# Reordered Vector-engine work in the last attention step and a three-stage software pipeline for the final layer norm

A Trainium2 kernel in raw Bass, reviewed for correctness before it was run.

## The reference

~~~python
import numpy as np
import jax
import jax.numpy as jnp
def _softmax(x, axis=-1):
    return jax.nn.softmax(x, axis=axis)
def _gelu(x):
    return jax.nn.gelu(x, approximate=True)
def _silu(x):
    return jax.nn.silu(x)
def _sigmoid(x):
    return jax.nn.sigmoid(x)
def _layernorm(x, axis=-1, eps=1e-05):
    m = jnp.mean(x, axis=axis, keepdims=True)
    v = jnp.var(x, axis=axis, keepdims=True)
    return (x - m) / jnp.sqrt(v + eps)
def _scatter_add(tgt, idx, src, axis=0):
    return tgt.at[idx].add(src)
def _segment_sum(src, seg, n):
    return jax.ops.segment_sum(src, seg, n)
kernel_name = 'mk_seq_postln_d1_jaxref_r8_02b1c3'
def setup_inputs(seed: int=0):
    np.random.seed(seed)
    _w = jnp.asarray
    def _L0_attn_setup():
        import jax, jax.numpy as jnp
        import numpy as np
        B, S, D = (1, 256, 512)
        H = 32
        QL = 192
        KVL = 64
        DN = 128
        DR = 64
        DV = 128
        BASE = 10000.0
        FACTOR = 40.0
        BFAST, BSLOW = (32.0, 1.0)
        OLD_CTX = 4096.0
        MSCALE = 1.0
        def _yarn_inv_freq():
            freqs = 1.0 / BASE ** (jnp.arange(0, DR, 2, dtype=jnp.float32) / DR)
            wavelengths = 2.0 * jnp.pi / freqs
            ramp = jnp.clip((wavelengths / OLD_CTX - BSLOW) / (BFAST - BSLOW), 0.0, 1.0)
            scale = 1.0 - ramp + ramp * FACTOR
            return (freqs / scale, MSCALE)
        def _apply_rope(x, inv_freq, mscale):
            seq = x.shape[-2]
            pos = jnp.arange(seq, dtype=jnp.float32)
            f = jnp.concatenate([pos[:, None] * inv_freq[None, :]] * 2, axis=-1)
            cos = jnp.cos(f) * mscale
            sin = jnp.sin(f) * mscale
            half = DR // 2
            x1, x2 = (x[..., :half], x[..., half:])
            c1, c2 = (cos[:, :half], cos[:, half:])
            s2 = sin[:, half:]
            return jnp.concatenate([x1 * c1 - x2 * s2, x1 * s2 + x2 * c2], axis=-1)
        key = jax.random.key(seed)
        ks = jax.random.split(key, 10)
        def glorot(k, shape):
            lim = np.sqrt(6.0 / (shape[0] + shape[1])).astype(np.float32)
            return jax.random.uniform(k, shape, jnp.float32, -lim, lim)
        return {'hidden_states': jax.random.normal(ks[0], (B, S, D), jnp.float32), 'w_q_down': glorot(ks[1], (D, QL)), 'w_q_up_nope': glorot(ks[2], (QL, H * DN)), 'w_q_up_rope': glorot(ks[3], (QL, H * DR)), 'w_kv_down': glorot(ks[4], (D, KVL)), 'w_k_rope': glorot(ks[5], (D, DR)), 'w_uk': glorot(ks[6], (H * DN, KVL)), 'w_uv': glorot(ks[7], (H * DV, KVL)), 'w_out': glorot(ks[8], (H * DV, D))}
    _L0_attn_in = _L0_attn_setup()
    def _L0_ffn_setup():
        import jax, jax.numpy as jnp
        import numpy as np
        R = 16
        NUM_EXPERTS = 8
        TOP_K = 2
        LORA_ALPHA = 32
        SCALING = LORA_ALPHA / R
        key = jax.random.key(seed)
        ks = jax.random.split(key, 6)
        d_in, d_out = (512, 512)
        x = jax.random.normal(ks[0], (4, 256, d_in), dtype=jnp.float32)
        W_base = jax.random.normal(ks[1], (d_out, d_in), dtype=jnp.float32) * 0.02
        b_base = jax.random.normal(ks[2], (d_out,), dtype=jnp.float32) * 0.02
        W_router = jax.random.normal(ks[3], (NUM_EXPERTS, d_in), dtype=jnp.float32) * 0.01
        A = jax.random.normal(ks[4], (NUM_EXPERTS, R, d_in), dtype=jnp.float32) * 0.02
        B = jax.random.normal(ks[5], (NUM_EXPERTS, d_out, R), dtype=jnp.float32) * 0.02
        return {'x': x, 'W_base': W_base, 'b_base': b_base, 'W_router': W_router, 'A': A, 'B': B}
    _L0_ffn_in = _L0_ffn_setup()
    _d = {'L0_attn_hidden_states': _L0_attn_in['hidden_states'], 'L0_attn_w_q_down': _L0_attn_in['w_q_down'], 'L0_attn_w_q_up_nope': _L0_attn_in['w_q_up_nope'], 'L0_attn_w_q_up_rope': _L0_attn_in['w_q_up_rope'], 'L0_attn_w_kv_down': _L0_attn_in['w_kv_down'], 'L0_attn_w_k_rope': _L0_attn_in['w_k_rope'], 'L0_attn_w_uk': _L0_attn_in['w_uk'], 'L0_attn_w_uv': _L0_attn_in['w_uv'], 'L0_attn_w_out': _L0_attn_in['w_out'], 'L0_ffn_W_base': _L0_ffn_in['W_base'], 'L0_ffn_b_base': _L0_ffn_in['b_base'], 'L0_ffn_W_router': _L0_ffn_in['W_router'], 'L0_ffn_A': _L0_ffn_in['A'], 'L0_ffn_B': _L0_ffn_in['B']}
    _x0 = _d['L0_attn_hidden_states']
    _d['L0_attn_hidden_states'] = jax.random.normal(jax.random.fold_in(jax.random.key(seed), 1), (1, 1024, 512), dtype=_x0.dtype)
    del _x0
    return _d
def reference(L0_attn_hidden_states, L0_attn_w_q_down, L0_attn_w_q_up_nope, L0_attn_w_q_up_rope, L0_attn_w_kv_down, L0_attn_w_k_rope, L0_attn_w_uk, L0_attn_w_uv, L0_attn_w_out, L0_ffn_W_base, L0_ffn_b_base, L0_ffn_W_router, L0_ffn_A, L0_ffn_B):
    def _L0_attn_ref(hidden_states, w_q_down, w_q_up_nope, w_q_up_rope, w_kv_down, w_k_rope, w_uk, w_uv, w_out):
        import jax, jax.numpy as jnp
        import numpy as np
        B, S, D = (1, 256, 512)
        H = 32
        QL = 192
        KVL = 64
        DN = 128
        DR = 64
        DV = 128
        BASE = 10000.0
        FACTOR = 40.0
        BFAST, BSLOW = (32.0, 1.0)
        OLD_CTX = 4096.0
        MSCALE = 1.0
        def _yarn_inv_freq():
            freqs = 1.0 / BASE ** (jnp.arange(0, DR, 2, dtype=jnp.float32) / DR)
            wavelengths = 2.0 * jnp.pi / freqs
            ramp = jnp.clip((wavelengths / OLD_CTX - BSLOW) / (BFAST - BSLOW), 0.0, 1.0)
            scale = 1.0 - ramp + ramp * FACTOR
            return (freqs / scale, MSCALE)
        def _apply_rope(x, inv_freq, mscale):
            seq = x.shape[-2]
            pos = jnp.arange(seq, dtype=jnp.float32)
            f = jnp.concatenate([pos[:, None] * inv_freq[None, :]] * 2, axis=-1)
            cos = jnp.cos(f) * mscale
            sin = jnp.sin(f) * mscale
            half = DR // 2
            x1, x2 = (x[..., :half], x[..., half:])
            c1, c2 = (cos[:, :half], cos[:, half:])
            s2 = sin[:, half:]
            return jnp.concatenate([x1 * c1 - x2 * s2, x1 * s2 + x2 * c2], axis=-1)
        b, s, _ = hidden_states.shape
        c_q = hidden_states @ w_q_down
        q_nope = (c_q @ w_q_up_nope).reshape(b, s, H, DN).transpose(0, 2, 1, 3)
        q_rope = (c_q @ w_q_up_rope).reshape(b, s, H, DR).transpose(0, 2, 1, 3)
        c_kv = hidden_states @ w_kv_down
        k_rope = (hidden_states @ w_k_rope)[:, None]
        inv_freq, mscale = _yarn_inv_freq()
        q_rope = _apply_rope(q_rope, inv_freq, mscale)
        k_rope = _apply_rope(k_rope, inv_freq, mscale)
        wuk = w_uk.reshape(H, DN, KVL)
        q_lat = jnp.einsum('bhsd,hdr->bhsr', q_nope, wuk)
        scores = jnp.einsum('bhsr,btr->bhst', q_lat, c_kv) + jnp.einsum('bhsd,btd->bhst', q_rope, k_rope[:, 0])
        scores = scores / jnp.sqrt(jnp.float32(DN + DR))
        causal = jnp.tril(jnp.ones((s, s), dtype=bool))
        scores = jnp.where(causal, scores, jnp.finfo(scores.dtype).min)
        probs = jax.nn.softmax(scores, axis=-1)
        out_lat = jnp.einsum('bhst,btr->bhsr', probs, c_kv)
        wuv = w_uv.reshape(H, DV, KVL)
        out = jnp.einsum('bhsr,hdr->bhsd', out_lat, wuv)
        out = out.transpose(0, 2, 1, 3).reshape(b, s, H * DV)
        return out @ w_out
    def _L0_ffn_ref(x, W_base, b_base, W_router, A, B):
        import jax, jax.numpy as jnp
        import numpy as np
        R = 16
        NUM_EXPERTS = 8
        TOP_K = 2
        LORA_ALPHA = 32
        SCALING = LORA_ALPHA / R
        orig_shape = x.shape
        d_in = x.shape[-1]
        x_flat = x.reshape(-1, d_in)
        logits = x_flat @ W_router.T
        probs = jax.nn.softmax(logits, axis=-1)
        topk_probs, topk_idx = jax.lax.top_k(probs, TOP_K)
        topk_probs = topk_probs / jnp.sum(topk_probs, axis=-1, keepdims=True)
        onehot = jax.nn.one_hot(topk_idx, NUM_EXPERTS, dtype=x.dtype)
        combine = jnp.einsum('nk,nke->ne', topk_probs, onehot)
        h = jnp.einsum('nd,erd->ner', x_flat, A)
        hw = h * combine[:, :, None]
        expert_out = jnp.einsum('ner,eor->no', hw, B) * SCALING
        base_out = x_flat @ W_base.T + b_base
        out = base_out + expert_out
        return out.reshape(*orig_shape[:-1], W_base.shape[0])
    x = L0_attn_hidden_states
    x = _layernorm(x + _L0_attn_ref(x, L0_attn_w_q_down, L0_attn_w_q_up_nope, L0_attn_w_q_up_rope, L0_attn_w_kv_down, L0_attn_w_k_rope, L0_attn_w_uk, L0_attn_w_uv, L0_attn_w_out), axis=-1)
    x = _layernorm(x + _L0_ffn_ref(x, L0_ffn_W_base, L0_ffn_b_base, L0_ffn_W_router, L0_ffn_A, L0_ffn_B), axis=-1)
    return x
_drawn_inputs = setup_inputs
def setup_inputs(seed=0):
    import zlib
    import numpy as np
    out = dict(_drawn_inputs(seed))
    spreads = {}
    factors = {'L0_attn_w_q_down': 5.36,
     'L0_attn_w_q_up_nope': 8.0,
     'L0_attn_w_q_up_rope': 5.65,
     'L0_attn_w_k_rope': 5.573,
     'L0_attn_w_uk': 8.0,
     'L0_ffn_b_base': 3.244}
    for name, (base, spread) in spreads.items():
        noise = np.random.default_rng([zlib.crc32(name.encode()), seed]).standard_normal(out[name].shape)
        drawn = base * np.exp(spread * noise) if base else spread * noise
        out[name] = jnp.asarray(drawn.astype(out[name].dtype))
    for name, factor in factors.items():
        out[name] = (out[name] * factor).astype(out[name].dtype)
    return out
~~~

## The kernel before

This version passed the check below.

Parts that the change does not touch are left out, as marked.

~~~python
from contextlib import ExitStack
import concourse.bass as bass
from concourse import mybir
F32 = mybir.dt.float32
F32R = mybir.dt.float32r
BF16 = mybir.dt.bfloat16
ALU = mybir.AluOpType
ACT = mybir.ActivationFunctionType
AX_X = mybir.AxisListType.X
P = 128
S = 1024
D = 512
H = 32
QL = 192
R = 64
DN = 128
PAIRS = H // 2
T = S // P
KD = D // P
BANK = 512
NE, RANK = 8, 16
LORA_SCALE = 32 / RANK
EPS = 1e-5
SCALE = float(1.0 / (DN + R) ** 0.5)
ROW_W = [S - P * j for j in range(T)]
ROW_AT = [sum(ROW_W[:j]) for j in range(T)]
HEAD_COLS = sum(ROW_W)
CHUNKS = [(0,), (1, 2), (3, 4), (5, 6, 7)]
EARLY_ROWS = 5
EXP_B = {(0, 3): 0, (0, 7): 1, (1, 4): 2, (1, 7): 3}
CHUNK_OF = [c for j in range(T) for c in range(len(CHUNKS)) if j in CHUNKS[c]]
Z_AT, A_AT, B_AT, ST_W = 0, 128, 256, 384
UNF = 16
BANKS = 6
PRE = [f"cq{part}_{c}" for part in (1, 2) for c in range(2)] + ["m", "ka_0", "kb_1", "kz"] \
# ... lines 36 to 63 left out
STEPS = PAIRS + 2
STEADY = 2
LOOP = (STEADY + 1, PAIRS - 3)
# ... lines 67 to 87 left out
PLAN, ALL_READS = plan()
GROWTH = {who: sum(reader(u) == who for u in step_uses(STEADY)) for who in ("row", "act", "dve")}
# ... lines 90 to 111 left out
def build(nc, xT, xres, wq_down, wk, qw, ow, tables, ident, ident16, mask16, rank_tab, ffn_w, bias, out):
    with ExitStack() as ctx:
        def sb(name, shape, dt=F32):
            return ctx.enter_context(nc.sbuf_tensor(name, shape, dt))
        def ps(name, shape, dt=F32):
            return ctx.enter_context(nc.psum_tensor(name, shape, dt))
        def sem(name):
            return ctx.enter_context(nc.semaphore(name))
# ... lines 120 to 154 left out
        max_dram = nc.dram_tensor("max_rows", (2, S), F32, kind="Internal").ap()
        inv_dram = nc.dram_tensor("inv_rows", (2, S), F32, kind="Internal").ap()
# ... lines 157 to 169 left out
        HW = NE * RANK + NE
# ... lines 171 to 180 left out
        small = [carve(T * NE).rearrange("p (i e) -> p i e", e=NE) for _ in range(8)]
        thin = [carve(T) for _ in range(10)]
        stats = carve(T * 6).rearrange("p (i n) -> p i n", i=T)
        moments = carve(T * 2).rearrange("p (i n) -> p i n", i=T)
        eps_sb = carve(1)
        base_hi = key_hi[:, :, :].rearrange("p a s -> p (a s)").rearrange("p (k n) -> p k n", k=KD)
        base_lo = key_lo[:, :, :].rearrange("p a s -> p (a s)").rearrange("p (k n) -> p k n", k=KD)
        x1T_hi = [t[:, :, :].rearrange("p a s -> p (a s)")[:, i * D:(i + 1) * D].rearrange("p (k t) -> p k t", k=KD)
                  for t in (q_hi, q_lo) for i in range(T // 2)]
        x1T_lo = [t[:, i * D:(i + 1) * D].rearrange("p (k t) -> p k t", k=KD)
                  for t in (c1_hi, c1_lo, c2_hh, att_hi) for i in range(2)]
        up_hi, up_lo = n_hi[:, :], n_lo[:, :]
        hT_hi, hT_lo = att_lo[:, :], c2_lo[:, :]
        hw = carve(T * P).rearrange("p (i n) -> p i n", i=T)
        res = carve(T * D).rearrange("p (i n) -> p i n", i=T)
        assert at[0] <= 4 * HEAD_COLS
        qnT = [qw_sb[:, h * 256:(h + 1) * 256] for h in range(2)]
        wuk = [qw_sb[:, 512 + h * R:512 + (h + 1) * R] for h in range(2)]
        wr1 = qw_sb[:, 640:896]
        wr2 = qw_sb[:, 896:1152]
        wuv = [ow_sb[:, h * R:(h + 1) * R] for h in range(2)]
        wout = [ow_sb[:, 128 + h * D:128 + (h + 1) * D] for h in range(2)]
        def rot_cols(t):
            return t.rearrange("p (a b) -> p a b", b=192)[:, :, 0:128]
        def lat_cols(t):
            return t.rearrange("p (a b) -> p a b", b=192)[:, :, 128:192]
        ld_x = [sem(f"ld_x{k}") for k in range(KD)]
        keys_swapped = sem("keys_swapped")
        ld_k = sem("ld_k")
        ld_tab = sem("ld_tab")
        ld_id = sem("ld_id")
        ld_y = sem("ld_y")
        ld_qw = sem("ld_qw")
        ld_ow = sem("ld_ow")
        ld_base = sem("ld_base")
        ld_ffn = sem("ld_ffn")
        max_written = sem("max_written")
        max_loaded = [sem("max_loaded_a"), sem("max_loaded_b")]
        inv_written = sem("inv_written")
        inv_loaded = sem("inv_loaded")
        job_done = sem("job_done")
        dve_read = sem("dve_read")
        act_read = sem("act_read")
        row_done = sem("row_done")
        row_copied = sem("row_copied")
        row_maxed = sem("row_maxed")
        centred = sem("centred")
        exped = sem("exped")
        summed = sem("summed")
        inv_ready = sem("inv_ready")
        att_done = sem("att_done")
        first_half_done = sem("first_half_done")
        att_scaled = sem("att_scaled")
        att_hi_set = sem("att_hi_set")
        att_lo_set = sem("att_lo_set")
        n_hi_set = sem("n_hi_set")
        c_hi_set = sem("c_hi_set")
        rot_set = sem("rot_set")
        fused_set = sem("fused_set")
        qk_hi_set = sem("qk_hi_set")
        qk_lo_set = sem("qk_lo_set")
        st_rot_hi = sem("st_rot_hi")
        st_rot_lo = sem("st_rot_lo")
        st_lat_hi = sem("st_lat_hi")
        st_lat_lo = sem("st_lat_lo")
        y_set = sem("y_set")
        kz_turned = sem("kz_turned")
        last_summed = sem("last_summed")
        moments_set = sem("moments_set")
        mean_linked = sem("mean_linked")
        spread_ready = sem("spread_ready")
        x1_set = sem("x1_set")
        x1_turned = sem("x1_turned")
        x1T_set = sem("x1T_set")
        hr_done = sem("hr_done")
        hr_set = sem("hr_set")
        logits_centred = sem("logits_centred")
        logits_exped = sem("logits_exped")
        hw_set = sem("hw_set")
        hw_turned = sem("hw_turned")
        hT_hi_set = sem("hT_hi_set")
        hT_lo_set = sem("hT_lo_set")
        w_hi_set = sem("w_hi_set")
        w_lo_set = sem("w_lo_set")
        x1T_hi_set = sem("x1T_hi_set")
        x1T_lo_set = sem("x1T_lo_set")
        ff_done = sem("ff_done")
        x1b_set = sem("x1b_set")
        var_ready = sem("var_ready")
        sd_ready = sem("sd_ready")
        norm_ready = sem("norm_ready")
        res_set = sem("res_set")
        out_written = sem("out_written")
        read_by = {"row": row_maxed, "act": act_read, "dve": dve_read}
        def run_steps(eng, step):
            for g in range(LOOP[0]):
                step(g, g % 2)
            with eng.Fori(LOOP[0], LOOP[1], 2) as g:
                step(g, LOOP[0] % 2)
                step(g + 1, 1 - LOOP[0] % 2)
            for g in range(LOOP[1], PAIRS):
                step(g, g % 2)
        ff_banks = [att_ps[:, 0, :], att_ps[:, 1, :]] + [bank_ps[:, n, :] for n in (0, 1, 2, 3, 4, 5)]
        assert [Use(PAIRS + 1, f"o_{i}").bank for i in range(T)] == [0, 1, 2, 3, 4, 5, 0, 1]
        def parts(g):
            if not isinstance(g, int):
                return True, True, True
            return g + 1 < PAIRS, g >= 1, g >= 2
        block = ctx.enter_context(nc.Block())
        @block.sync
        def _(sp):
            for k in range(KD):
                sp.dma_start(wqd_sb[:, k, :], wq_down[:, k, :]).then_inc(ld_x[k], 16)
                sp.dma_start(xT_sb[:, k, :], xT[:, k, :]).then_inc(ld_x[k], 16)
            sp.dma_start(qw_sb[:, :], qw[0, :, :]).then_inc(ld_qw, 16)
            sp.dma_start(wk_sb, wk).then_inc(ld_k, 16)
            sp.dma_start(cos_sin[:, :, :], tables).then_inc(ld_tab, 16)
            sp.dma_start(id32[:, :], ident).then_inc(ld_id, 16)
            sp.dma_start(id16[:, :], ident16).then_inc(ld_id, 16)
            sp.dma_start(causal16[:, :], mask16).then_inc(ld_id, 16)
            sp.dma_start(ow_sb[:, :], ow[0, :, :]).then_inc(ld_ow, 16)
            for hl, (keys, split) in enumerate(((key_hi, qk_hi_set), (key_lo, qk_lo_set))):
                sp.wait_ge(split, 2)
                for c in range(2):
                    for half in range(2):
                        src, dst = slice(R * half, R * half + R), slice(R * (1 - half), R * (1 - half) + R)
                        cols = slice(c * BANK, (c + 1) * BANK)
                        sp.dma_start(keys[dst, 1 - c, cols].bitcast(F32), keys[src, c, cols].bitcast(F32)).then_inc(keys_swapped, 16)
            sp.dma_start(y[:, :, :], xres.rearrange("(i p) d -> p i d", p=P)).then_inc(ld_y, 16)
            def values_of(*targets):
                return [t if isinstance(t, int) else sp.to_reg(t) for t in targets]
            def maxima(g, h):
                reduced, written, used = values_of(Use(g, f"t{'ab'[h]}_1").read,
                                                   (2 * g + h + 1) * UNF, (2 * g + h - 1) * T)
                sp.wait_ge(dve_read, reduced)
                sp.dma_start(max_dram[h, :].rearrange("(p i) -> p i", i=T), max_col[:, h, :]).then_inc(max_written, 16)
                sp.wait_ge(max_written, written)
                if not isinstance(g, int) or g > 0:
                    sp.wait_ge(centred, used)
                sp.dma_start(maxes[:, h, :], max_dram[h:h + 1, :].partition_broadcast(P).rearrange("p a s -> p (a s)")
                             ).then_inc(max_loaded[h], 16)
            def inverses(g):
                ready0, ready1, written, split = values_of(2 * g - 1, 2 * g, g * (2 * UNF), g - 1)
                sp.wait_ge(inv_ready, ready0)
                sp.dma_start(inv_dram[0, :].rearrange("(p i) -> p i", i=T), inv_col[:, 0, :]).then_inc(inv_written, 16)
                sp.wait_ge(inv_ready, ready1)
                sp.dma_start(inv_dram[1, :].rearrange("(p i) -> p i", i=T), inv_col[:, 1, :]).then_inc(inv_written, 16)
                if not isinstance(g, int) or g > 1:
                    sp.wait_ge(att_lo_set, split)
                sp.wait_ge(inv_written, written)
                for h in range(2):
                    sp.dma_start(att[R * h:R * h + R, :],
                                 inv_dram[h:h + 1, :].partition_broadcast(R).rearrange("p a s -> p (a s)")
                                 ).then_inc(inv_loaded, 16)
            def step(g, par):
                queries, vals, _ = parts(g)
                if queries:
                    sp.wait_ge(st_lat_lo, g + 1)
                    sp.wait_ge(st_rot_hi, 2 * g + 2)
                    sp.wait_ge(st_rot_lo, 2 * g + 2)
                    src = qw[g + 1, :, :] if isinstance(g, int) else qw[bass.ds(g + 1, 1), :, :].rearrange("a p n -> p (a n)")
                    sp.dma_start(qw_sb[:, :], src).then_inc(ld_qw, 16)
                maxima(g, 0)
                maxima(g, 1)
                if vals:
                    inverses(g)
                    sp.wait_ge(n_hi_set, g)
                    src = ow[g, :, :] if isinstance(g, int) else ow[bass.ds(g, 1), :, :].rearrange("a p n -> p (a n)")
                    sp.dma_start(ow_sb[:, :], src).then_inc(ld_ow, 16)
            run_steps(sp, step)
            sp.wait_ge(att_done, PAIRS - 1)
            sp.wait_ge(summed, 2 * T * (PAIRS - 1))
            n = KD * D + KD * HW + D
            for k in range(KD):
# ... lines 355 to 359 left out
            for i in range(T):
                sp.wait_ge(res_set, i + 1)
                sp.dma_start(out[i * P:(i + 1) * P, :], res[:, i, :]).then_inc(out_written, 16)
            sp.wait_ge(out_written, 16 * T)
        @block.tensor
        def _(pe):
# ... lines 366 to 561 left out
            def base(i):
# ... lines 563 to 566 left out
                for k in range(KD):
                    hi, lo = x1T_hi[i][:, k, :], x1T_lo[i][:, k, :]
                    pe.matmul(ff_banks[i], hi, base_hi[:, k, :], start=(k == 0), stop=False)
                    pe.matmul(ff_banks[i], hi, base_lo[:, k, :], start=False, stop=False)
                    pe.matmul(ff_banks[i], lo, base_hi[:, k, :], start=False, stop=False)
            def lora_up(i):
                pe.wait_ge(hT_lo_set, i // 4 + 1)
                tokens = slice(i * P, (i + 1) * P)
                pe.matmul(ff_banks[i], hT_hi[:, tokens], up_hi, start=False, stop=False)
                pe.matmul(ff_banks[i], hT_hi[:, tokens], up_lo, start=False, stop=False)
                pe.matmul(ff_banks[i], hT_lo[:, tokens], up_hi, start=False, stop=True).then_inc(ff_done, 1)
            pe.wait_ge(ld_ffn, 3 * UNF)
            pe.wait_ge(w_lo_set, 1)
# ... lines 580 to 602 left out
        def _(act):
# ... lines 604 to 711 left out
            for i in range(T):
                act.wait_ge(moments_set, i + 1)
                act.activation(thin[0][:, i:i + 1], moments[:, i, 1:2], ACT.Sqrt, bias=eps_sb).then_inc(spread_ready, 1)
                if i >= 3:
                    copy_x1(i - 3)
# ... lines 717 to 726 left out
            def apply_norm(i):
                act.wait_ge(norm_ready, i + 1)
                act.activation(res[:, i, :], res[:, i, :], ACT.Identity, scale=thin[9][:, i:i + 1],
                               bias=thin[2][:, i:i + 1]).then_inc(res_set, 1)
            for i in range(T):
                act.wait_ge(var_ready, i + 1)
                act.activation(thin[8][:, i:i + 1], moments[:, i, 1:2], ACT.Sqrt, bias=eps_sb).then_inc(sd_ready, 1)
                if i > 0:
                    apply_norm(i - 1)
            apply_norm(T - 1)
        @block.gpsimd
        def _(pool):
# ... lines 739 to 750 left out
            def queries(n):
                for c in range(2):
                    for h in range(2):
# ... lines 754 to 758 left out
                        rot = slice(R * (1 - h), R * (1 - h) + R)
                        pool.tensor_tensor(fused[rot, h, :], fused[rot, h, :], turned[rot, :], ALU.add
                                           ).then_inc(fused_set, 1)
                    pool.wait_ge(fused_set, 4 * n + 2 * c + 4)
# ... lines 763 to 767 left out
            def sum_head(head, h, slot, prev):
# ... lines 769 to 771 left out
                for j in range(1, T):
# ... lines 773 to 775 left out
                    before = row(slot, 0)[:, P:] if j == 1 else acc[:, P * j:]
                    pool.tensor_tensor(acc[:, P * j:], before, row(slot, j), ALU.add).then_inc(summed, 1)
                    if j == 1:
                        pool.tensor_copy(acc[:, 0:P], row(slot, 0)[:, 0:P]).then_inc(summed, 1)
# ... lines 780 to 806 left out
            for i in range(T):
                pool.wait_ge(x1_set, i + 1)
                pool.tensor_tensor(res[:, i, :], y[:, i, :], bias_sb, ALU.add).then_inc(x1b_set, 1)
        @block.vector
        def _(dve):
# ... lines 812 to 823 left out
            def rotate(n, step_g, c, between=None):
                cols = slice(c * BANK, (c + 1) * BANK)
                o = job(step_g, f"fz_{c}")
                dve.wait_ge(fused_set, 4 * n + 2 * c + 2)
                dve.tensor_tensor(turned[:, :], o, cos_sin[:, 1, cols], ALU.mult).then_inc(dve_read, 1)
                for h in range(2):
                    if between:
# ... lines 831 to 833 left out
                    dve.wait_ge(qk_lo_set, 4 * n + 2 * c + h + 1)
                    dve.tensor_tensor(fused[rot, h, :], o[rot, :], cos_sin[rot, 0, cols], ALU.mult
                                      ).then_inc(rot_set, 1)
            def split(n, hi, lo, cols, before):
                for h in range(2):
                    rot = slice(R * (1 - h), R * (1 - h) + R)
                    dve.wait_ge(rot_set, before + h + 1)
                    dve.tensor_tensor(fused[rot, h, :], fused[rot, h, :], turned[rot, :], ALU.add
                                      ).then_inc(fused_set, 1)
                for h in range(2):
# ... lines 844 to 850 left out
            def keys():
                for c in range(2):
                    rot = slice(R * (1 - c), R * (1 - c) + R)
                    o = job(None, f"k{'ab'[c]}_{c}")
                    dve.tensor_tensor(fused[rot, c, :], o[rot, :], cos_sin[rot, 0, c * BANK:(c + 1) * BANK], ALU.mult
                                      ).then_inc(rot_set, 1)
                o = job(None, "kz")
                for c in range(2):
                    rot = slice(R * (1 - c), R * (1 - c) + R)
                    ins = dve.tensor_tensor(turned[rot, :], o[rot, :], cos_sin[rot, 1, c * BANK:(c + 1) * BANK], ALU.mult)
                    ins.then_inc(kz_turned if c == 0 else dve_read, 1)
                dve.wait_ge(kz_turned, 1)
                dve.wait_ge(dve_read, Use(None, "kz").read)
                split(0, key_hi, key_lo, [slice(0, BANK), slice(BANK, S)], 0)
            def max_row(g, h, j, slot):
# ... lines 866 to 878 left out
                dve.tensor_tensor(after, before, fresh, ALU.max).then_inc(row_maxed, 1)
            def centre_row(head, h, j, slot):
                if j == 0:
                    dve.wait_ge(max_loaded[h], (head + 2 - h) * (UNF // 2))
                    dve.wait_ge(row_copied, (head + 1) * T)
                r = row(slot, j)
                dve.tensor_tensor(r, r, maxes[:, h, P * j:], ALU.subtract).then_inc(centred, 1)
            def reduce_turned(g, kind, h, col, op):
                for c in range(2):
                    o = job(g, f"{kind}{'ab'[h]}_{c}")
                    dve.tensor_reduce(col[:, h, 4 * c:4 * c + 4], o.rearrange("p (i t) -> p i t", i=4), AX_X, op
                                      ).then_inc(dve_read, 1)
            def invert(g, h):
                dve.wait_ge(dve_read, Use(g, f"l{'ab'[h]}_1").read)
                dve.reciprocal(inv_col[:, h, :], sum_col[:, h, :]).then_inc(inv_ready, 1)
            def add_output(g, lo, hi):
                for i in range(lo, hi):
                    o = job(g, f"o_{i}")
                    dve.tensor_tensor(y[:, i, :], y[:, i, :], o, ALU.add).then_inc(dve_read, 1)
            def scale_latents(n):
                dve.wait_ge(att_done, n + 1)
                dve.wait_ge(inv_loaded, (n + 1) * 2 * UNF)
                dve.tensor_tensor(att[:, :], att[:, :], att_ps[:, :, :].rearrange("p c n -> p (c n)"), ALU.mult
                                  ).then_inc(att_scaled, 1)
            def scale_half(c):
                if c == 0:
                    dve.wait_ge(first_half_done, 1)
                    dve.wait_ge(inv_loaded, PAIRS * 2 * UNF)
                else:
                    dve.wait_ge(att_done, PAIRS)
                cols = slice(c * BANK, (c + 1) * BANK)
                dve.tensor_tensor(att[:, cols], att[:, cols], att_ps[:, c, :], ALU.mult).then_inc(att_scaled, 1)
            def split_half(c):
                cols = slice(c * BANK, (c + 1) * BANK)
                dve.wait_ge(att_hi_set, PAIRS + c)
                dve.tensor_tensor(att_lo[:, cols], att[:, cols], att_hi[:, cols].bitcast(F32), ALU.subtract
                                  ).then_inc(att_lo_set, 1)
            def split_n(g):
                o = job(g, "n")
                dve.wait_ge(n_hi_set, g)
                dve.tensor_tensor(n_lo[:, :], o, n_hi[:, :].bitcast(F32), ALU.subtract).then_inc(dve_read, 1)
            def early_rows(g):
                if isinstance(g, int) and g < 2:
                    return 2 * g
                return T if isinstance(g, int) and g == PAIRS - 1 else EARLY_ROWS
            def step(g, par):
                queries_, vals, output = parts(g)
                a_slot, b_slot, old_b = 2 * par, 2 * par + 1, 2 * (1 - par) + 1
                for j in range(T):
                    max_row(g, 0, j, a_slot)
                    if vals:
                        left = list(range(early_rows(g - 1), T))
                        for k in left[j - 1:j] if 0 < j < T - 1 else left[j - 1:] if j else []:
                            centre_row(2 * g - 1, 1, k, old_b)
                    if output and j == 6:
                        scale_latents(g - 2)
                for j in range(T):
                    max_row(g, 1, j, b_slot)
                if queries_:
                    latent_weights(g + 1, g)
                if vals:
                    reduce_turned(g, "l", 0, sum_col, ALU.add)
                    invert(g, 0)
                if output and queries_:
                    add_output(g, 0, 4)
                reduce_turned(g, "t", 0, max_col, ALU.max)
                reduce_turned(g, "t", 1, max_col, ALU.max)
                centred_rows = 0
                if isinstance(g, int) and g == 0:
                    queries_alone(1, 0)
                elif queries_:
                    rotate(g + 1, g, 0)
                    if output:
                        add_output(g, 4, 8)
                    rotate(g + 1, g, 1, lambda i: centre_row(2 * g, 0, i, a_slot))
                    for j in (2, 3):
                        centre_row(2 * g, 0, j, a_slot)
                    centred_rows = 4
                else:
                    add_output(g, 0, 8)
                if vals:
                    split_n(g)
                    reduce_turned(g, "l", 1, sum_col, ALU.add)
                    invert(g, 1)
                for j in range(centred_rows, T):
                    centre_row(2 * g, 0, j, a_slot)
                for j in range(early_rows(g)):
                    if not queries_ and j == 0:
                        scale_latents(g - 1)
                    centre_row(2 * g + 1, 1, j, b_slot)
            n = 0
            for part, (hi, lo) in enumerate(((c1_hi, c1_lo), (c2_hh, c2_lo))):
                for c in range(2):
                    o = job(None, f"cq{part + 1}_{c}")
                    n += 1
                    dve.wait_ge(c_hi_set, n)
                    rows = slice(0, P if part == 0 else R)
                    cols = slice(c * BANK, (c + 1) * BANK)
                    dve.tensor_tensor(lo[rows, cols], o[rows, :], hi[rows, cols].bitcast(F32), ALU.subtract
                                      ).then_inc(dve_read, 1)
            dve.wait_ge(ld_tab, UNF)
            latent_weights(0, None)
            keys()
            queries_alone(0, None)
            dve.wait_ge(ld_y, UNF)
            run_steps(dve, step)
            acc, slot = psum_p[:, 1, :], 3
            dve.wait_ge(job_done, Use(PAIRS - 1, "lb_1").done)
            for j in range(1, T):
                dve.wait_ge(exped, (2 * PAIRS - 1) * len(CHUNKS) + CHUNK_OF[j] + 1)
                if j > 1:
                    dve.wait_ge(last_summed, j)
                before = row(slot, 0)[:, P:] if j == 1 else acc[:, P * j:]
                dve.tensor_tensor(acc[:, P * j:], before, row(slot, j), ALU.add).then_inc(last_summed, 1)
                if j == 1:
                    dve.tensor_copy(acc[:, 0:P], row(slot, 0)[:, 0:P]).then_inc(last_summed, 1)
            for h in range(2):
                reduce_turned(PAIRS, "l", h, sum_col, ALU.add)
                invert(PAIRS, h)
            add_output(PAIRS, 0, 8)
            scale_half(0)
            split_n(PAIRS)
            split_half(0)
            scale_half(1)
            split_half(1)
            linked = [0]
            def link(ins):
                linked[0] += 1
                ins.then_inc(mean_linked, 1)
                dve.wait_ge(mean_linked, linked[0])
            link(dve.memset(eps_sb, EPS))
            def normalise(i):
                dve.wait_ge(spread_ready, i + 1)
                link(dve.reciprocal(thin[1][:, i:i + 1], thin[0][:, i:i + 1]))
                dve.tensor_scalar(y[:, i, :], y[:, i, :], moments[:, i, 0:1], thin[1][:, i:i + 1], ALU.subtract, ALU.mult
                                  ).then_inc(x1_set, 1)
            def copy_down(i):
                dve.wait_ge(hr_done, i + 1)
                dve.tensor_copy(hr[:, i, :], bank_ps[:, 4 + i % 2, 0:HW]).then_inc(hr_set, 1)
            for i in range(T):
                add_output(PAIRS + 1, i, i + 1)
                dve.wait_ge(dve_read, Use(PAIRS + 1, f"o_{i}").read)
                link(dve.bn_stats(stats[:, i, :], y[:, i, :]))
                dve.bn_aggr(moments[:, i, :], stats[:, i, :]).then_inc(moments_set, 1)
                if i > 0:
                    normalise(i - 1)
                if i > 3:
                    copy_down(i - 4)
            normalise(T - 1)
            for i in range(T - 4, T):
                copy_down(i)
            dve.wait_ge(hr_set, T)
            def over(t):
                return t.unsqueeze(2).broadcast_to([P, T, NE])
            logits = hr[:, :, NE * RANK:]
            centred_l, probs, is_top, ranked, first, rest, second, weight = small
            top1, total, inv_total, at1, top2, at2 = thin[2:8]
            link(dve.tensor_reduce(top1, logits, AX_X, ALU.max))
            dve.tensor_tensor(centred_l, logits, over(top1), ALU.subtract).then_inc(logits_centred, 1)
            dve.wait_ge(logits_exped, 1)
            link(dve.tensor_reduce(total, probs, AX_X, ALU.add))
            link(dve.reciprocal(inv_total, total))
            link(dve.tensor_tensor(probs, probs, over(inv_total), ALU.mult))
            dve.wait_ge(ld_ffn, 3 * UNF)
            def take_largest(values_, largest, place, chosen):
                link(dve.tensor_reduce(largest, values_, AX_X, ALU.max))
                link(dve.tensor_tensor(is_top, values_, over(largest), ALU.is_equal))
                link(dve.tensor_tensor(ranked, is_top, rank_sb, ALU.mult))
                link(dve.tensor_reduce(place, ranked, AX_X, ALU.max))
                link(dve.tensor_tensor(chosen, rank_sb, over(place), ALU.is_equal))
            take_largest(probs, top1, at1, first)
            link(dve.scalar_tensor_tensor(out=rest, in0=first, scalar=-2.0, in1=probs, op0=ALU.mult, op1=ALU.add))
            take_largest(rest, top2, at2, second)
            link(dve.tensor_tensor(weight, first, second, ALU.add))
            link(dve.tensor_tensor(weight, weight, probs, ALU.mult))
            link(dve.tensor_tensor(total, top1, top2, ALU.add))
            link(dve.reciprocal(inv_total, total))
            link(dve.scalar_tensor_tensor(out=weight, in0=weight, scalar=LORA_SCALE, in1=over(inv_total),
                                          op0=ALU.mult, op1=ALU.mult))
            for i in range(T):
                ins = dve.tensor_tensor(hw[:, i, :].rearrange("p (e r) -> p e r", e=NE),
                                        hr[:, i, 0:NE * RANK].rearrange("p (e r) -> p e r", e=NE),
                                        weight[:, i, :].unsqueeze(2).broadcast_to([P, NE, RANK]), ALU.mult)
            ins.then_inc(hw_set, 1)
            for c in range(2):
                cols = slice(c * BANK, (c + 1) * BANK)
                dve.wait_ge(hT_hi_set, c + 1)
                dve.tensor_tensor(hT_lo[:, cols], bank_ps[:, 4 + c, :], hT_hi[:, cols].bitcast(F32), ALU.subtract
                                  ).then_inc(hT_lo_set, 1)
            def finish(i):
                dve.wait_ge(sd_ready, i + 1)
                link(dve.reciprocal(thin[9][:, i:i + 1], thin[8][:, i:i + 1]))
                dve.scalar_tensor_tensor(out=thin[2][:, i:i + 1], in0=moments[:, i, 0:1], scalar=-1.0,
                                         in1=thin[9][:, i:i + 1], op0=ALU.mult, op1=ALU.mult).then_inc(norm_ready, 1)
            for i in range(T):
                dve.wait_ge(x1b_set, i + 1)
                dve.wait_ge(ff_done, i + 1)
                link(dve.tensor_tensor(res[:, i, :], res[:, i, :], ff_banks[i], ALU.add))
                link(dve.bn_stats(stats[:, i, :], res[:, i, :]))
                dve.bn_aggr(moments[:, i, :], stats[:, i, :]).then_inc(var_ready, 1)
                if i > 0:
                    finish(i - 1)
            finish(T - 1)
def kernel(**inputs):
    import numpy as np
    import concourse.bacc as bacc
    from concourse import mybir as mb
    from concourse.bass_utils import run_bass_kernel_spmd
    def get(name):
        return np.asarray(inputs[name])
    def tiles(a):
        return np.ascontiguousarray(a.reshape(-1, 128, a.shape[-1]).transpose(1, 0, 2))
    def swap(a):
        return np.concatenate([a[..., 32:], a[..., :32]], -1)
    x = get("L0_attn_hidden_states")[0]
    w_qd = get("L0_attn_w_q_down")
    w_kv, w_kr = get("L0_attn_w_kv_down"), get("L0_attn_w_k_rope")
    nope = get("L0_attn_w_q_up_nope").reshape(192, 32, 128).transpose(1, 2, 0)
    nope = np.concatenate([nope, nope[:, :, 128:]], -1)
    nope = nope.reshape(16, 2, 128, 256).transpose(0, 2, 1, 3).reshape(16, 128, 512)
    uk = get("L0_attn_w_uk").reshape(16, 2, 128, 64).transpose(0, 2, 1, 3).reshape(16, 128, 128)
    rope = get("L0_attn_w_q_up_rope").reshape(192, 16, 2, 64).transpose(1, 0, 2, 3)
    rot = np.concatenate([swap(rope[:, :, 1]), swap(rope[:, :, 0]), rope[:, :, 0], rope[:, :, 1]], -1)
    qw = np.concatenate([nope, uk, rot[:, 0:128], np.concatenate([rot[:, 128:], rot[:, 128:]], 1)], -1)
    uv = get("L0_attn_w_uv").reshape(16, 2, 128, 64).transpose(0, 2, 1, 3).reshape(16, 128, 128)
    wo = get("L0_attn_w_out").reshape(16, 2, 128, 512).transpose(0, 2, 1, 3).reshape(16, 128, 1024)
    f32 = np.float32
    freqs = f32(1.0) / f32(10000.0) ** (np.arange(0, 64, 2, dtype=f32) / f32(64))
    ramp = np.clip((f32(2.0 * np.pi) / freqs / f32(4096.0) - f32(1.0)) / f32(31.0), f32(0), f32(1))
    inv_freq = freqs / (f32(1.0) - ramp + ramp * f32(40.0))
    angle = (np.arange(1024, dtype=f32)[:, None] * inv_freq[None, :]).T
    cos, sin = np.cos(angle), np.sin(angle)
    tables = np.stack([np.tile(cos, (4, 1)), np.concatenate([-sin, sin, -sin, sin], 0)], 1).astype(f32)
    import ml_dtypes
    t = np.arange(128)
    arrays = {
        "in_xT": np.ascontiguousarray(tiles(np.ascontiguousarray(x.T))),
        "in_x": x,
        "in_wq_down": tiles(np.concatenate([w_qd, w_qd[:, 128:]], -1)),
        "in_wk": tiles(np.concatenate([swap(w_kr), swap(w_kr), w_kv, w_kr, w_kr, w_kv], -1)),
        "in_qw": qw, "in_ow": np.concatenate([uv, wo], -1),
        "in_tables": tables,
        "in_ident": np.eye(128, dtype=f32),
        "in_ident16": np.eye(128, dtype=f32).astype(ml_dtypes.bfloat16),
        "in_mask16": np.where(t[None, :] < t[:, None], f32(-3e38), f32(0)).astype(ml_dtypes.bfloat16),
        "in_rank": np.tile(np.arange(8, 0, -1).astype(f32), (128, 8)),
        "in_ffn": np.concatenate([
            tiles(get("L0_ffn_W_base").T).reshape(128, -1),
            tiles(np.concatenate([get("L0_ffn_A").reshape(128, 512).T, get("L0_ffn_W_router").T], -1)).reshape(128, -1),
            get("L0_ffn_B").transpose(0, 2, 1).reshape(128, 512)], -1),
        "in_bias": get("L0_ffn_b_base")[None, :],
    }
    arrays = {k: np.ascontiguousarray(v) for k, v in arrays.items()}
    nc = bacc.Bacc("TRN2", target_bir_lowering=False, num_devices=1)
    args = [nc.dram_tensor(k, v.shape, mb.dt.from_np(v.dtype), kind="ExternalInput").ap() for k, v in arrays.items()]
    out = nc.dram_tensor("out", (1024, 512), mb.dt.float32, kind="ExternalOutput").ap()
    build(nc, *args, out)
    r = run_bass_kernel_spmd(nc, [arrays], core_ids=[0])
    return r.results[0]["out"].reshape(1, 1024, 512)
~~~

## The change

The change shortens two stretches at the end of the kernel where the Vector engine stands idle. In the last attention step, the first row of the last head is centred before the previous pair's latents are scaled, so that work covers the wait for the inverse sums. The final layer norm becomes a skewed loop in which the residual add of tile i, the statistics of tile i-1 and the reciprocal and bias of tile i-2 share one iteration. Three new semaphores, `ff_added`, `ff_stats_set` and `rstd_set`, replace the serial `link` waits, so in trips 2 to 8 each result gets an independent instruction between its producer and its consumer.

~~~diff
--- before.py
+++ after.py
@@ -265,8 +265,11 @@
         x1T_hi_set = sem("x1T_hi_set")
         x1T_lo_set = sem("x1T_lo_set")
         ff_done = sem("ff_done")
         x1b_set = sem("x1b_set")
+        ff_added = sem("ff_added")
+        ff_stats_set = sem("ff_stats_set")
+        rstd_set = sem("rstd_set")
         var_ready = sem("var_ready")
         sd_ready = sem("sd_ready")
         norm_ready = sem("norm_ready")
         res_set = sem("res_set")
@@ -962,11 +965,11 @@
                     invert(g, 1)
                 for j in range(centred_rows, T):
                     centre_row(2 * g, 0, j, a_slot)
                 for j in range(early_rows(g)):
+                    centre_row(2 * g + 1, 1, j, b_slot)
                     if not queries_ and j == 0:
                         scale_latents(g - 1)
-                    centre_row(2 * g + 1, 1, j, b_slot)
             n = 0
             for part, (hi, lo) in enumerate(((c1_hi, c1_lo), (c2_hh, c2_lo))):
                 for c in range(2):
                     o = job(None, f"cq{part + 1}_{c}")
@@ -1064,22 +1067,28 @@
                 cols = slice(c * BANK, (c + 1) * BANK)
                 dve.wait_ge(hT_hi_set, c + 1)
                 dve.tensor_tensor(hT_lo[:, cols], bank_ps[:, 4 + c, :], hT_hi[:, cols].bitcast(F32), ALU.subtract
                                   ).then_inc(hT_lo_set, 1)
-            def finish(i):
-                dve.wait_ge(sd_ready, i + 1)
-                link(dve.reciprocal(thin[9][:, i:i + 1], thin[8][:, i:i + 1]))
-                dve.scalar_tensor_tensor(out=thin[2][:, i:i + 1], in0=moments[:, i, 0:1], scalar=-1.0,
-                                         in1=thin[9][:, i:i + 1], op0=ALU.mult, op1=ALU.mult).then_inc(norm_ready, 1)
-            for i in range(T):
-                dve.wait_ge(x1b_set, i + 1)
-                dve.wait_ge(ff_done, i + 1)
-                link(dve.tensor_tensor(res[:, i, :], res[:, i, :], ff_banks[i], ALU.add))
-                link(dve.bn_stats(stats[:, i, :], res[:, i, :]))
-                dve.bn_aggr(moments[:, i, :], stats[:, i, :]).then_inc(var_ready, 1)
-                if i > 0:
-                    finish(i - 1)
-            finish(T - 1)
+            for i in range(T + 2):
+                a, b, c = i, i - 1, i - 2
+                if a < T:
+                    dve.wait_ge(x1b_set, a + 1)
+                    dve.wait_ge(ff_done, a + 1)
+                    dve.tensor_tensor(res[:, a, :], res[:, a, :], ff_banks[a], ALU.add).then_inc(ff_added, 1)
+                if 0 <= b < T:
+                    dve.wait_ge(ff_added, b + 1)
+                    dve.bn_stats(stats[:, b, :], res[:, b, :]).then_inc(ff_stats_set, 1)
+                if c >= 0:
+                    dve.wait_ge(sd_ready, c + 1)
+                    dve.reciprocal(thin[9][:, c:c + 1], thin[8][:, c:c + 1]).then_inc(rstd_set, 1)
+                if 0 <= b < T:
+                    dve.wait_ge(ff_stats_set, b + 1)
+                    dve.bn_aggr(moments[:, b, :], stats[:, b, :]).then_inc(var_ready, 1)
+                if c >= 0:
+                    dve.wait_ge(rstd_set, c + 1)
+                    dve.scalar_tensor_tensor(out=thin[2][:, c:c + 1], in0=moments[:, c, 0:1], scalar=-1.0,
+                                             in1=thin[9][:, c:c + 1], op0=ALU.mult, op1=ALU.mult
+                                             ).then_inc(norm_ready, 1)
 def kernel(**inputs):
     import numpy as np
     import concourse.bacc as bacc
     from concourse import mybir as mb
~~~

## The check

The check is the build for the chip, then a run in the instruction-level simulator with its race detector on. The run must end, and the outputs must be finite and agree with the reference within bounds. The ways it can end:

A. it passes
B. a data race: two accesses to the same memory (SBUF, PSUM or DRAM) that nothing orders, a PSUM bank conflict among them
C. a semaphore race: a wait that different increments can meet, or an increment or clear that is not ordered with a wait and can change what the wait sees
D. deadlock or hang: instructions wait on each other for ever, whether the build finds the cycle, the simulator stops, or the run times out
E. NaN or inf turns up in an output or on the way
F. wrong values: finite, but they differ from the reference by more than the check allows
G. a read of memory that was never written or still holds another tile's data, or an access out of bounds
H. the build refuses the kernel: no space, an operand or instruction that the hardware rules do not allow, or a check of the builder such as low-precision accumulation
I. the chip stops the program with an error

## The review, before the run

**Last attention step: deadlock.** The move acts only where `queries_` is false, which is g = 15. There `centre_row(31, 1, 0, 3)` now precedes `scale_latents(14)`.

- `centre_row` waits for `max_loaded[1]` ≥ (31+2-1)·8 = 256. SP issues that load in `maxima(15, 1)`, before `inverses(15)`.
- `maxima(15, 1)` needs the `tb_1` reduction, which DVE has already done in this step. It also needs `centred` ≥ 30·8 = 240, which is reached when head 29 finishes in the first row loop. Neither depends on `att_scaled` 15.
- `centre_row` also waits for `row_copied` ≥ 256. ACT's code is not shown, so this is the least visible wait.
- By this point DVE has read `la`, `ta`, `tb`, eight `o_i`, `n` and `lb` after the rows of head 31. Those are well over six jobs in a ring of `BANKS = 6`, so the row banks must already have been released and reused. ACT's copies out of them therefore come before this point.
- Ordinary steps already centre early rows of head 2g+1 before `scale_latents(g-1)`, which runs at j == 6 of the next step.

**Last attention step: data.** Row 0 of slot 3 and `att` are disjoint. The max load orders the in-place subtraction after the max reads, through `dve_read`, SP and `max_loaded`. DVE is the only incrementer of `centred`, and its totals are unchanged. ACT may see 249 before `att_scaled` reaches 15, which blocks nothing.

**Final loop: counts.** The loop runs i = 0..9, with a in 0..7, b in 0..7 (i = 1..8) and c in 0..7 (i = 2..9). `ff_added`, `ff_stats_set`, `var_ready`, `rstd_set` and `norm_ready` each reach 8, the number their consumers expect.

**Final loop: cross-engine cycle.**
- At i = 2, DVE waits for `sd_ready` ≥ 1. ACT raises it from `var_ready` 1, posted at i = 1.
- ACT then needs `var_ready` 2, which DVE posts at i = 2 after the reciprocal. It raises `sd_ready` 2 before `apply_norm(0)` waits for `norm_ready` 1, also posted at i = 2.
- The pattern shifts by one per trip. At i = 9, DVE needs `sd_ready` 8, fed by `bn_aggr(7)` at i = 8.
- The wait for `ff_done` a+1 now precedes `bn_aggr(a-1)`. The tile matmuls consume x1 and LoRA data, and their eight entries in `ff_banks` are distinct, so PE does not need the norm's progress.

**Final loop: same-engine hazards.** The Trainium skill's page "VectorE: DVE Perf Modes" says the pipeline drain does not make a same-engine read-after-write safe, so each such edge needs a wait.
- `res[b]` into `bn_stats`: `dve.wait_ge(ff_added, b + 1)`. The count may already be b+2, but the increments come in order from one engine. `split` uses `rot_set` the same way.
- `stats[b]` into `bn_aggr`: `dve.wait_ge(ff_stats_set, b + 1)`.
- `thin[9]` into the bias product: `dve.wait_ge(rstd_set, c + 1)`.
- `moments[c]` into the bias product: no direct DVE wait, but `var_ready`, ACT's Sqrt and `sd_ready` c+1 order it.

**Reuse of storage.**
- `apply_norm` overwrites `res[i]` after `norm_ready`. The statistics read came earlier, through `ff_stats_set` and `var_ready`.
- `stats` and `moments` from the first norm were released by `spread_ready` and the later chain through `x1_set`.
- `thin[2]` was `top1`, whose last read is linked. Concurrent uses of `moments` and the `thin` tiles touch different tile columns.
- Pool's write of `res` is ordered by `x1b_set`, and PE's bank by `ff_done`.

**Other checks.** The kernel now uses about 74 semaphores of the 256 on the core, of which some are reserved. Shapes, dtypes and arithmetic match the old code. The reused names a, b and c are not free variables of any visible closure. No other visible code waits on `mean_linked`, so the smaller number of links does not matter.

**Least trust:** `centre_row` ahead of `scale_latents(14)`, because ACT's ordering is hidden. The bank-ring argument closes it.

Chances: A 93%, B 2.5%, C 1%, D 2%, E 0.3%, F 0.6%, G 0.2%, H 0.3%, I 0.1%.

Forecast: A.

## The result

The version passed the check.

## Which parts matter

Each of these was run through the same check:

- the change without its part at lines 966 to 968 (from `if not queries_ and j == 0:`) of the kernel before: passed the check
- the change without its part at lines 1068 to 1081 (from `def finish(i):`) of the kernel before: passed the check

## Why

The change has two independent parts. The whole change passed, and it also passed with either part left out. Neither part therefore depends on the other.

**Moved call in the last attention step.** The new order matters only where `queries_` is false, which is g = 15. Rows of head 31 are centred in slot 3. `scale_latents(14)` multiplies `att` by `att_ps`, so the two calls share no storage. What remains to check is whether the row's own waits can be met without the scaling.

- Those waits sit inside `centre_row` under `if j == 0`, so they moved with the call.
- `max_loaded[1]` must reach (31 + 2 - 1) · 8 = 256, which is sixteen loads of 16.
- SP issues the last of these loads in `maxima(g, 1)`, which stands before `inverses(g)` in SP's step. That load asks for `centred` at 240. DVE reaches 240 when it finishes head 29 in the first row loop of the step.
- `row_copied` must reach 256. The increments of that count are in omitted lines. The passing run shows that the wait is met.
- The wait for `inv_loaded` in `scale_latents(14)` is met by loads that SP issues after the maxima. SP does not need row 0 of head 31 for it.

Had the subtraction been written without its two `j == 0` waits, the order against the load of `maxes` would have been lost (not run).

**Final norm: the cross-engine cycle.** In one trip, DVE's `dve.wait_ge(sd_ready, c + 1)` stands before its `bn_aggr` of tile b. ACT's `act.wait_ge(var_ready, i + 1)` stands before the Sqrt that posts `sd_ready`. The skew keeps this open.

- In trip i, DVE needs the Sqrt of tile i-2. That Sqrt needs the `bn_aggr` of tile i-2, posted in trip i-1.
- On ACT, `apply_norm(i-4)` comes before that Sqrt. It needs `norm_ready` i-3, which DVE posted in trip i-2.

With c equal to b, DVE would wait at `sd_ready` for a Sqrt whose `var_ready` is posted only by the `bn_aggr` behind that same wait. That would hang (not run).

**Final norm: read-after-write on DVE.** The Trainium skill's page "VectorE: DVE Perf Modes" says that the pipeline drain does not make these reads safe. Each edge has a counted wait:

- `ff_added` from the add to `bn_stats`;
- `ff_stats_set` from `bn_stats` to `bn_aggr`;
- `rstd_set` from the reciprocal to the bias product;
- `var_ready`, ACT's Sqrt and `sd_ready` from `bn_aggr` to the read of `moments[:, c, 0:1]`.

Only DVE raises the three new counters, so a count that runs one ahead still proves the earlier tile. In trip 1 nothing stands between `bn_stats` and `bn_aggr` of tile 0 except that wait, so dropping it would leave the edge bare (not run).

**Counts.** Trips run 0 to 9. Inside its guards each of a, b and c takes the values 0 to 7, so every counter ends at 8. With `range(T + 1)`, `norm_ready` would stop at 7 and `apply_norm(7)` would wait for ever (not run).

**Reuse.** `apply_norm` overwrites `res` only after `norm_ready`, which follows the statistics through `ff_stats_set` and `var_ready`. The first norm's last read of `moments` is ordered by `x1_set`, Pool's add and `x1b_set`.

**Not settled.** No run removed a single wait, so which waits are strictly needed is reasoning from the code. Whether either part saves time is not shown.

## On a chip

A pass leaves the time gained open, and no chip run is shown. The final norm's same-engine read-after-write edges, of the kind the skill's page on the Vector engine warns about, are covered by waits in the code. That page also warns of dense semaphore increments deadlocking another engine, but by the code the final norm still makes five DVE increments per tile, as before.

## The review in hindsight

The forecast was right. For the final norm, the deciding step was tracing DVE and ACT trip by trip: "It raises `sd_ready` 2 before `apply_norm(0)` waits for `norm_ready` 1". That shows why keeping c one tile behind b avoids a cycle. For the moved call, it was placing `maxima(15, 1)` before `inverses(15)` in SP's order and finding that its waits do not depend on `att_scaled` 15.

One argument is weaker than it reads. The review says "The bank-ring argument closes it" about `row_copied`. The ring's plan and the row copies are in omitted lines, and the printed `read_by` maps `row` to `row_maxed`, not to `row_copied`. So that was a plausible inference that the printed lines do not establish; the run settled it. The "about 74 semaphores" count agrees with the printed declarations.

## What to carry to other kernels

When a serial chain on the Vector engine becomes a skewed loop, list every read-after-write edge and find a counted wait, or a round trip through another engine, for each. Then write out both engines' waits in code order for the first trips and the last, and check that what feeds each wait does not stand behind that same wait, on its own engine or through the other engine's waits. When a call moves past another, check which waits move with it and whether their producers depend on the call that was passed.
